# A change to a kernel

A Trainium2 kernel in raw Bass. Each change is traced through the code before it is run; then its result is given, and at the end why.

## The inputs

From the reference program:

~~~python
kernel_name = 'mk_decoder_preln_d1_seqx_r4_0ad0e3'
~~~

The reference program's inputs, by name, type and shape:

~~~text
x: float32 [8, 512, 256]
ctx_512: float32 [8, 512, 128]
L0_attn_W_qkv: float32 [768, 256]
L0_attn_b_qkv: float32 [768]
L0_attn_W_out: float32 [256, 256]
L0_attn_b_out: float32 [256]
L0_xattn_Wk: float32 [256, 256]
L0_xattn_bk: float32 [256]
L0_xattn_Wq: float32 [256, 256]
L0_xattn_bq: float32 [256]
L0_xattn_Wv: float32 [256, 256]
L0_xattn_bv: float32 [256]
L0_xattn_Wck: float32 [128, 256]
L0_xattn_bck: float32 [256]
L0_xattn_Wcq: float32 [256, 256]
L0_xattn_bcq: float32 [256]
L0_xattn_Wcv: float32 [128, 256]
L0_xattn_bcv: float32 [256]
L0_xattn_Wp: float32 [256, 256]
L0_xattn_bp: float32 [256]
L0_ffn_Wg: float32 [256, 16]
L0_ffn_w1: float32 [16, 256, 1024]
L0_ffn_w2: float32 [16, 1024, 256]
~~~

## The kernel

This version passes the check below. Parts that the changes do not touch are left out, as marked.

~~~python
from contextlib import ExitStack
import numpy as np
import concourse.bass as bass
from concourse import mybir
F32 = mybir.dt.float32
F16 = mybir.dt.float16
BF16 = mybir.dt.bfloat16
U32 = mybir.dt.uint32
ALU = mybir.AluOpType
ACT = mybir.ActivationFunctionType
AX_X = mybir.AxisListType.X
P = 128
NB, T, D, DC = 8, 512, 256, 128
H, HD = 16, 16
TT = T // P
FT = D // P
GH = 4
NG = H // GH
SLOTS = NG * TT * 2
S_UNITS = H * TT
RING_S = RING_K = 3
LEAD = 12
E, CAP, F = 16, NB * T // 16, 1024
FF = F // P
STACK = 96
MROWS = STACK + 2
MSCALE = 1024.0
SM_SCALE = HD ** -0.5
P_RING = 4
NEG = -1e30
LN_EPS = 1e-5
def q_from(kind, kt):
    return kt * P if kind == "B" else 0
class Body:
    def __init__(self, kind, prev, nxt, nx2, n, dn=0, route=False):
        self.kind, self.prev, self.nxt, self.nx2, self.route = kind, prev, nxt, nx2, route
        self.parity = n % 2
        self.fin = prev if prev in ("A", "C") else None
        self.n, self.dn = n, dn
        self.base, self.stride, self.i = {}, {}, 0
    def at(self, sem, k=0):
        return self.base[sem] + self.i * self.stride.get(sem, 0) + k if self.stride.get(sem, 0) \
            else self.base[sem] + k
    def batch(self, ahead=0):
        n = self.n + ahead
        if n < NB:
            return n + self.dn * self.i if self.dn else n
        b = (n - NB) // 2
        return b + (self.dn // 2) * self.i if self.dn else b
    def counts(self):
# ... lines 51 to 75 left out
        rope = 4 * int(self.nx2 == "A")
        for s in ("rope_in", "rope_cos", "rope_sin", "rope_out"):
            c[s] = rope
        c["swap_in"] = 32 * rope
# ... lines 80 to 89 left out
    def av(self, t):
        kind = self.kind if t >= 3 else self.prev
        if not kind:
            return None
        half = (t + 1) % 2
        unit = (t - 3 - half) % SLOTS
        first = q_from(kind, unit % 8 // 2)
        q0, q1 = max(first, half * T // 2), (half + 1) * T // 2
        return (t < 3, unit, q0, q1, q0 == first) if q0 < q1 else None
    def av_count(self, t):
        return sum(self.av(i) is not None for i in range(t + 1))
    def jobs(self):
        out = []
        if self.nxt:
            out += [(2, "v", 0), (4, "v", 1), (29, "negmax", 0)]
        if self.kind:
            out += [(5, "negmax", 1), (13, "negmax", 2), (21, "negmax", 3)]
        if self.nx2 in ("A", "B"):
            out += [(7, "xT", 0), (9, "xT", 1), (11, "proj", 0), (14, "proj", 1), (17, "proj", 2), (20, "proj", 3)]
        if self.nx2 == "C":
            out += [(7, "ctxT", 0), (9, "proj", 0), (11, "proj", 1), (14, "proj", 2), (17, "proj", 3)]
        if self.fin:
            out += [(23, "out", 0), (25, "out", 1)] if self.kind else [(6, "out", 0), (7, "out", 1)]
        if self.route:
            out += [(19, "zT", 0), (20, "zT", 1), (22, "logits", 0), (25, "count", 0)]
        return sorted(out, key=lambda j: j[0])
    def freed(self, idx):
        if idx < 0:
            return ("rope_in" if self.n < 0 else "negmax_rows" if self.kind else "route_dve"), 0
        _, name, j = self.jobs()[idx]
        if name == "proj":
            return ("rope_in" if self.nx2 == "A" else "lo_out"), j + 1
        if name == "negmax":
            return "negmax_rows", (j if j else 4) if self.kind else 1
        return {"xT": ("xT_out", j + 1), "ctxT": ("ctxT_out", 1), "zT": ("zT_out", j + 1), "v": ("v_out", 2 * j + 2),
                "out": ("x_out", j + 1), "logits": ("route_dve", 2),
                "count": ("route_dve", 12)}[name]
ROUTE_STEPS = 20
# ... lines 128 to 155 left out
def stretches(eng, blocks):
    for times, bodies in blocks:
        if times == 1:
            for b in bodies:
                yield b
        else:
            with eng.Fori(0, times) as i:
                for b in bodies:
                    b.i = i
                    yield b
                    b.i = 0
def need(eng, sem, value):
    if not isinstance(value, int) or value > 0:
        eng.wait_ge(sem, value)
def build(nc, a):
    blocks, total = plan()
    ctx = ExitStack()
    with ctx:
        def sb(name, shape, dt):
            return ctx.enter_context(nc.sbuf_tensor(name, shape, dt))
        def sem(name):
            return ctx.enter_context(nc.semaphore(name))
        parts_dram = nc.dram_tensor("parts_scratch", [2, 2, 2, D, T], F16).ap()
        recip_dram = nc.dram_tensor("recip_scratch", [H, T], F32).ap()
        rows_dram = nc.dram_tensor("rows_scratch", [E * CAP, D], F32).ap()
        expert_dram = nc.dram_tensor("expert_scratch", [E * CAP, D], F32).ap()
        psS = ctx.enter_context(nc.psum_tensor("psS", [P, RING_S, T], F32))
        psK = ctx.enter_context(nc.psum_tensor("psK", [P, RING_K, T], F32))
        psO = ctx.enter_context(nc.psum_tensor("psO", [P, T], F32))
        psM = ctx.enter_context(nc.psum_tensor("psM", [P, T], F32))
        X = sb("X", [P, NB, TT * D], F32)
        stack = sb("stack", [P, 2, 2, H * T], F16)
        probs = sb("probs", [P, P_RING, 2, T], F32)
        V = sb("V", [P, 2, TT, H * 2 * HD], F32)
        parts = sb("parts", [P, 2, FT, 2, T], F16)
        xn = sb("xn", [P, TT, D], F32)
        xT = sb("xT", [P, FT, T], F32)
        U = sb("U", [P, 2, T], F32)
# ... lines 194 to 198 left out
        wo1 = sb("wo1", [P, FT, D], F32)
        wx = sb("wx", [P, 4, FT, D], F32)
        wc = sb("wc", [P, 2, D], F32)
        wp = sb("wp", [P, FT, D], F32)
        wg = sb("wg", [P, FT, E], F32)
        shared = sb("shared", [P, 3072 + 1536], F32)
        rope_cs = shared[:, 0:1024].rearrange("p (s t) -> p s t", s=2)
        rope_x = shared[:, 1024:2048].rearrange("p (s t) -> p s t", s=2)
        rope_c = shared[:, 2048:2560]
        rope_s = shared[:, 2560:3072]
        wqkv = shared[:, 3072:4608].rearrange("p (k n) -> p k n", k=FT)
# ... lines 210 to 213 left out
        bias_v = sb("bias_v", [P, 3, D], F32)
        bias_o = sb("bias_o", [P, 2, D], F32)
        bias_qk = sb("bias_qk", [P, 6, FT], F32)
        consts = sb("consts", [P, 4 * P + TT * E], F32)
        ident = consts[:, 0:P]
        expert_no = consts[:, 4 * P:4 * P + TT * E]
        halves = sb("halves", [P, 4, P], BF16)
        ident_bf, mask_q, mask_k, tri = (halves[:, j, :] for j in range(4))
        ones_bf = sb("ones_bf", [P, P], BF16)
        ident_h = sb("ident_h", [P, P], F16)
# ... lines 224 to 238 left out
        w1_sb = [free0[:, 2048 * c:2048 * (c + 1)].rearrange("p (k f) -> p k f", k=FT) for c in range(2)]
        w2_sb = [free0[:, 4096 + 2048 * c:4096 + 2048 * (c + 1)].rearrange("p (k m) -> p k m", k=FF) for c in range(2)]
# ... lines 241 to 249 left out
        x0_in, x_in, w_in, w1_in0, cst_in = (sem(n) for n in ("x0_in", "x_in", "w_in", "w1_in0", "cst_in"))
        zeroed, rows_zero, stack_set0, stack_set1, cst_set, v_ones, misc_set = (
            sem(n) for n in ("zeroed", "rows_zero", "stack_set0", "stack_set1", "cst_set", "v_ones", "misc_set"))
        w1_in, w2_in, rows_in, eo_stored = ([sem(f"{n}_{c}") for c in range(2)]
                                            for n in ("w1_in", "w2_in", "rows_in", "eo_stored"))
# ... lines 255 to 258 left out
        def s_unit(b, t, j):
            u = 2 * (t + LEAD) + j
            later = u >= S_UNITS
            return later, u % S_UNITS, 2 * t + j if b.kind else 2 * t + j - 2 * (SLOTS - LEAD)
        def has_s(b, later):
            return b.nxt if later else b.kind
        def stack_of(parity, q_or_k):
            return stack[:, parity, q_or_k, :].rearrange("p (h t) -> p h t", h=H)
        def v_of(parity):
            return V[:, parity, :, :].rearrange("p k (h c) -> p k h c", h=H)
        def evacuated(b, t):
            if t == 2 and b.prev:
                return NG - 1
            return t // 8 - 1 if b.kind and t > 2 and t % 8 == 2 else None
        block = ctx.enter_context(nc.Block())
        @block.sync
        def _(sp):
            sp.dma_start(X[:, 0, :].rearrange("p (t d) -> p t d", t=TT),
                         a["x"][0].rearrange("(t p) d -> p t d", p=P)).then_inc(x0_in, 16)
            sp.dma_start(consts[:, :], a["consts"]).then_inc(cst_in, 16)
            sp.dma_start(wqkv, a["W_qkv_T"].rearrange("(k p) n -> p k n", p=P)).then_inc(w1_in0, 16)
            sp.dma_start(rope_cs, a["rope"].rearrange("s p t -> p s t")).then_inc(w1_in0, 16)
            for j, name in enumerate(("A_bq", "A_bk", "L0_xattn_bq", "L0_xattn_bk", "L0_xattn_bcq", "L0_xattn_bck")):
                src = a["L0_attn_b_qkv"][D * j:D * (j + 1)] if j < 2 else a[name]
                with nc.allow_non_contiguous_dma("a bias per feature, once"):
                    sp.dma_start(bias_qk[:, j, :], src.rearrange("(f p) -> p f", p=P)).then_inc(w1_in0, 16)
            for j, src in enumerate((a["L0_attn_b_qkv"][2 * D:3 * D], a["L0_xattn_bv"], a["L0_xattn_bcv"])):
                sp.dma_start(bias_v[:, j, :], src.rearrange("(o n) -> o n", o=1).to_broadcast([P, D])).then_inc(w1_in0, 16)
            for j, src in enumerate((a["L0_attn_b_out"], a["L0_xattn_bp"])):
                sp.dma_start(bias_o[:, j, :], src.rearrange("(o n) -> o n", o=1).to_broadcast([P, D])).then_inc(w1_in0, 16)
            for n in range(1, NB):
                sp.dma_start(X[:, n, :].rearrange("p (t d) -> p t d", t=TT),
                             a["x"][n].rearrange("(t p) d -> p t d", p=P)).then_inc(x_in, 16)
            sp.dma_start(wo1[:, :, :], a["W_out_T"].rearrange("(k p) n -> p k n", p=P)).then_inc(w_in, 16)
            for j, name in enumerate(("L0_xattn_Wq", "L0_xattn_Wk", "L0_xattn_Wv", "L0_xattn_Wcq")):
                sp.dma_start(wx[:, j, :, :], a[name].rearrange("(k p) n -> p k n", p=P)).then_inc(w_in, 16)
            sp.dma_start(wc[:, 0, :], a["L0_xattn_Wck"]).then_inc(w_in, 16)
            sp.dma_start(wc[:, 1, :], a["L0_xattn_Wcv"]).then_inc(w_in, 16)
            sp.dma_start(wp[:, :, :], a["L0_xattn_Wp"].rearrange("(k p) n -> p k n", p=P)).then_inc(w_in, 16)
            sp.dma_start(wg[:, :, :], a["L0_ffn_Wg"].rearrange("(k p) n -> p k n", p=P)).then_inc(w_in, 16)
            sp.wait_ge(zeroed, 1)
            for j in range(2):
                sp.dma_start(rows_dram.rearrange("(j p r) d -> j p (r d)", j=2, p=P)[j],
                             probs[:, :, :, :].rearrange("p r h t -> p (r h t)")).then_inc(rows_zero, 16)
            for b in stretches(sp, blocks):
                np_ = 1 - b.parity
                jobs = b.jobs()
                for t in range(SLOTS):
                    if t == 0 and b.nx2 == "C":
                        need(sp, s["ctxT_out"], b.at("ctxT_out"))
                        if b.n == 7:
                            sp.wait_ge(s["lo_out"], b.at("lo_out"))
                        sp.dma_start(ctx_sb, a["ctx"][bass.ds(b.batch(2), 1)].rearrange("o (t p) c -> p (o t) c", p=P)
                                     ).then_inc(s["ctx_in"], 16)
# ... lines 313 to 333 left out
                    if b.nxt and t == 2:
                        sp.wait_ge((stack_set0, stack_set1)[np_], 2)
                        sp.wait_ge(s["parts_stored"], b.at("parts_stored"))
                        for qk, slots in ((0, (0, 0, 1, 1)), (1, (0, 1, 0, 1))):
# ... lines 338 to 341 left out
                    for slot, name, j in jobs:
# ... lines 343 to 345 left out
                        if b.nx2 == "A" and t == slot:
                            sp.wait_ge(s["rope_in"], b.at("rope_in", j + 1))
                            for o in range(2):
                                sp.dma_start(rope_s[o::2, :], rope_x[1 - o::2, j % 2, :]).then_inc(s["swap_in"], 16)
                        if t == slot + (3 if b.nx2 == "A" else 1):
                            sp.wait_ge(s["lo_out"], b.at("lo_out", j + 1))
                            sp.dma_start(parts_dram[b.parity, qk, :, ft * P:(ft + 1) * P, :].rearrange("s p t -> p s t"),
                                         parts[:, qk, ft, :, :]).then_inc(s["parts_stored"], 16)
                    if b.n == 23 and t == 16:
                        for c in range(2):
                            sp.dma_start(w1_sb[c], a["L0_ffn_w1"][c].rearrange("(k p) f -> p k f", p=P)).then_inc(w1_in[c], 16)
                            sp.dma_start(w2_sb[c], a["L0_ffn_w2"][c].rearrange("(k p) m -> p k m", p=P)).then_inc(w2_in[c], 16)
            sp.wait_ge(s["scattered"], total["scattered"])
            def load_rows(e, c):
                sp.dma_start(rows_sb[c], rows_dram[bass.ds(e * CAP, CAP), :].rearrange("(s p) m -> p s m", p=P)
                             ).then_inc(rows_in[c], 16)
            def store_out(e, c):
                need(sp, y_out, e + 1)
                sp.dma_start(expert_dram[bass.ds(e * CAP, CAP), :].rearrange("(s p) m -> p s m", p=P), eo_sb[c]
                             ).then_inc(eo_stored[c], 16)
            for c in range(2):
                load_rows(c, c)
            with sp.Fori(0, E // 2 - 1) as i:
                for c in range(2):
                    need(sp, hid_done, (i * 2 + c + 1) * 4)
                    sp.dma_start(w1_sb[c], a["L0_ffn_w1"][bass.ds(i * 2 + 2 + c, 1)].rearrange("o (k p) f -> p (o k) f", p=P)
                                 ).then_inc(w1_in[c], 16)
# ... lines 373 to 375 left out
                    sp.dma_start(w2_sb[c], a["L0_ffn_w2"][bass.ds(i * 2 + 2 + c, 1)].rearrange("o (k p) m -> p (o k) m", p=P)
                                 ).then_inc(w2_in[c], 16)
# ... lines 378 to 380 left out
            for n in range(NB):
                sp.wait_ge(got_used, n * TT + TT)
                sp.dma_start(a["out"][n].rearrange("(t p) d -> p t d", p=P),
                             X[:, n, :].rearrange("p (t d) -> p t d", t=TT)).then_inc(out_stored, 16)
            sp.wait_ge(out_stored, 16 * NB)
        @block.tensor
        def _(pe):
            pe.wait_ge(cst_set, 7)
            pe.wait_ge(w1_in0, 16 * 13)
            for b in stretches(pe, blocks):
                np_ = 1 - b.parity
                jobs = b.jobs()
# ... lines 393 to 525 left out
            pe.wait_ge(s["av_out"], total["av_out"])
            def transpose_rows(c, loaded, free):
                pe.wait_ge(rows_in[c], loaded)
                need(pe, rowsT_out, free)
                for m in range(FT):
                    for st in range(2):
                        mm = nc.tensor.transpose(psR[c][:, m * CAP + st * P:m * CAP + (st + 1) * P],
                                                 rows_sb[c][:, st, m * P:(m + 1) * P], ident)
                mm.then_inc(rowsT_done, 1)
            def hidden(e, c, loaded):
                pe.wait_ge(w1_in[c], loaded)
                pe.wait_ge(rowsT_out, e + 1)
                for f2 in range(FF // 2):
                    need(pe, hid_out, e * 4 + f2 - 3)
                    for i in range(2):
                        f = 2 * f2 + i
                        for k in range(FT):
                            mm = nc.tensor.matmul(psH[f2][:, i * CAP:(i + 1) * CAP], w1_sb[c][:, k, f * P:(f + 1) * P],
                                                  rowsT[c][:, k, :], start=k == 0, stop=k == FT - 1)
                    mm.then_inc(hid_done, 1)
            def output(e, c, loaded, free):
                pe.wait_ge(w2_in[c], loaded)
                pe.wait_ge(hid_out, e * 4 + 4)
                need(pe, y_out, free)
                for st in range(2):
                    for f in range(FF):
                        mm = nc.tensor.matmul(psY[c][:, st * D:(st + 1) * D], hT[c][:, f, st * P:(st + 1) * P],
                                              w2_sb[c][:, f, :], start=f == 0, stop=f == FF - 1)
                mm.then_inc(y_done, 1)
# ... lines 555 to 574 left out
        def _(act):
            act.wait_ge(rows_zero, 32)
            act.wait_ge(w1_in0, 16 * 13)
            for b in stretches(act, blocks):
                np_ = 1 - b.parity
                jobs = b.jobs()
                for t in range(SLOTS):
                    g = evacuated(b, t)
                    if g is not None:
                        act.wait_ge(s["av_done"], b.at("av_done", b.av_count(t)))
                        if t == 2:
                            used = b.at("packed_1")
# ... lines 587 to 600 left out
                    for idx, (slot, name, j) in enumerate(jobs):
                        if slot == t and name in ("xT", "zT", "ctxT", "proj", "negmax"):
# ... lines 603 to 622 left out
                            else:
# ... lines 624 to 629 left out
                                nc.scalar.copy(mrows[:, :], psM[0:2 * GH, 0:T // 2].bitcast(F16)
                                               ).then_inc(s["negmax_rows"], 1)
                                act.wait_ge(s["negmax_rows"], b.at("negmax_rows", k))
                                par = b.parity if j else np_
                                for part in range(2):
                                    act.dma_start(stack_of(par, 0)[STACK + part:STACK + part + 1, GH * g:GH * (g + 1), :],
                                                  mrows[GH * part:GH * (part + 1), :]).then_inc(s[f"negmax_in_{g % 2}"], 16)
                        if name == "proj" and b.nx2 == "A" and t == slot + 2:
                            act.wait_ge(s["rope_out"], b.at("rope_out", j + 1))
                            if j == 0:
                                need(act, s["parts_stored"], b.at("parts_stored"))
                            nc.scalar.copy(parts[:, j % 2, j // 2, 0, :], rope_s).then_inc(s["hi_out"], 1)
                        if name == "logits" and slot == t:
                            act.wait_ge(s["route_dve"], b.at("route_dve", 2))
                            nc.scalar.activation(rt[:, 1, :], rt[:, 0, :], ACT.Exp).then_inc(s["route_exp"], 1)
            def out_rows(e, c):
                act.wait_ge(rowsT_done, e + 1)
                need(act, hid_done, e * 4 - 4)
                nc.scalar.copy(rowsT[c].rearrange("p m s -> p (m s)"), psR[c]).then_inc(rowsT_out, 1)
            def out_y(e, c, stored):
                act.wait_ge(y_done, e + 1)
                need(act, eo_stored[c], stored)
                nc.scalar.copy(eo_sb[c].rearrange("p s m -> p (s m)"), psY[c]).then_inc(y_out, 1)
            out_rows(0, 0)
            out_rows(1, 1)
# ... lines 655 to 666 left out
        def _(dve):
            nc.vector.memset(probs[:, :, :, :], 0.0).then_inc(zeroed, 1)
            nc.vector.memset(minus_half[:, :], -0.5).then_inc(misc_set, 1)
            nc.vector.memset(filled[:, :], 0.0).then_inc(misc_set, 1)
            dve.wait_ge(cst_in, 16)
            nc.vector.tensor_copy(ident_bf, ident).then_inc(cst_set, 1)
            nc.vector.tensor_copy(ident_h[:, :], ident).then_inc(cst_set, 1)
            for j, dst in ((1, mask_q), (2, mask_k), (3, tri)):
                nc.vector.tensor_copy(dst, consts[:, j * P:(j + 1) * P]).then_inc(cst_set, 1)
            nc.vector.memset(ones_bf[:, :], 1.0).then_inc(cst_set, 1)
            nc.vector.memset(V[:, :, :, :].rearrange("p a k (h c) -> p (a k) h c", h=H)[:, :, :, HD:2 * HD], 1.0
                             ).then_inc(cst_set, 1)
            dve.wait_ge(cst_set, 7)
            nc.vector.memset(stack[64:96, 0, :, :], 0.0).then_inc(stack_set0, 1)
            nc.vector.memset(stack[96:98, 0, 1, :], MSCALE).then_inc(stack_set0, 1)
            dve.wait_ge(w1_in0, 16 * 13)
            def layernorm(b, batch, t, first, k):
                if t in (first, first + 1):
                    for tt in range(2 * (t - first), 2 * (t - first) + 2):
                        o = nc.vector.bn_stats(stats[:, tt, :], X[:, bass.ds(batch, 1), tt * D:(tt + 1) * D].rearrange("p o d -> p (o d)"))
                if t == first + 1:
                    o.then_inc(s["bn_done"], 1)
                    need(dve, s["bn_done"], b.at("bn_done", k))
                    mean_e, ss_e, mean_o, ss_o = (stats[:, :, c] for c in (1, 2, 4, 5))
                    nc.vector.tensor_tensor(lnt[:, 0, :], mean_e, mean_o, ALU.add)
                    nc.vector.tensor_tensor(lnt[:, 1, :], mean_e, mean_o, ALU.subtract)
                    nc.vector.tensor_tensor(lnt[:, 2, :], ss_e, ss_o, ALU.add).then_inc(s["ln_step"], 1)
                    dve.wait_ge(s["ln_step"], b.at("ln_step", 3 * k - 2))
                    nc.vector.tensor_tensor(lnt[:, 3, :], lnt[:, 1, :], lnt[:, 1, :], ALU.mult).then_inc(s["ln_step"], 1)
                    nc.vector.tensor_scalar(lnt[:, 5, :], lnt[:, 0, :], 0.5, None, ALU.mult)
                    dve.wait_ge(s["ln_step"], b.at("ln_step", 3 * k - 1))
                    nc.vector.scalar_tensor_tensor(out=lnt[:, 4, :], in0=lnt[:, 3, :], scalar=D / 4.0, in1=lnt[:, 2, :],
                                                   op0=ALU.mult, op1=ALU.add).then_inc(s["ln_step"], 1)
                    dve.wait_ge(s["ln_step"], b.at("ln_step", 3 * k))
                    nc.vector.tensor_scalar(lnt[:, 6, :], lnt[:, 4, :], 1.0 / D, LN_EPS, ALU.mult, ALU.add
                                            ).then_inc(s["ln_var"], 1)
                if t in (first + 2, first + 3):
                    dve.wait_ge(s["ln_rstd"], b.at("ln_rstd", k))
                    need(dve, s["scattered"], b.at("scattered"))
                    need(dve, s["xT_out"], b.at("xT_out", 2 * (k - 1)))
                    for tt in range(2 * (t - first) - 4, 2 * (t - first) - 2):
                        o = nc.vector.tensor_scalar(xn[:, tt, :], X[:, bass.ds(batch, 1), tt * D:(tt + 1) * D].rearrange("p o d -> p (o d)"),
                                                    lnt[:, 5, tt:tt + 1], rstd[:, tt:tt + 1], ALU.subtract, ALU.mult)
                if t == first + 3:
                    o.then_inc(s["ln_out"], 1)
            for b in stretches(dve, blocks):
# ... lines 713 to 715 left out
                for t in range(SLOTS):
# ... lines 717 to 750 left out
                    if ln and t in range(3, 7):
                        if b.nx2 == "A" and t == 3:
                            dve.wait_ge(*((x0_in, 16) if b.n == -2 else (x_in, 16 * (NB - 1))))
                        layernorm(b, b.batch(2), t, 3, 1)
                    if b.n == -2 and t == 7:
                        nc.vector.memset(stack[64:96, 1, :, :], 0.0).then_inc(stack_set1, 1)
                        nc.vector.memset(stack[96:98, 1, 1, :], MSCALE).then_inc(stack_set1, 1)
                    for idx, (slot, name, j) in enumerate(jobs):
# ... lines 759 to 761 left out
                        if name == "proj" and b.nx2 != "A":
                            ft, qk = j // 2, j % 2
                            dve.wait_ge(s["hi_out"], b.at("hi_out", j + 1))
                            nc.vector.scalar_tensor_tensor(
                                out=parts[:, qk, ft, 1, :], in0=psM[:, :],
                                scalar=bias_qk[:, 2 * "ABC".index(b.nx2) + qk, ft:ft + 1], in1=parts[:, qk, ft, 0, :],
                                op0=ALU.add, op1=ALU.subtract).then_inc(s["lo_out"], 1)
                        elif name == "v":
                            dve.wait_ge(s["jobs_done"], done)
# ... lines 771 to 777 left out
                        elif name == "out":
                            dve.wait_ge(s["jobs_done"], done)
                            need(dve, s["x_bias"], b.at("x_bias", 0))
                            xs = X[:, bass.ds(b.batch(-1), 1), 2 * j * D:2 * (j + 1) * D].rearrange("p o d -> p (o d)")
                            nc.vector.tensor_tensor(xs, psM[:, :], xs, ALU.add).then_inc(s["x_out"], 1)
                    for slot, name, j in jobs:
                        if name == "proj" and b.nx2 == "A" and t == slot + 2:
                            dve.wait_ge(s["rope_sin"], b.at("rope_sin", j + 1))
                            nc.vector.tensor_tensor(rope_s, rope_s, rope_c, ALU.add).then_inc(s["rope_out"], 1)
# ... lines 787 to 789 left out
                        def chain(ins, k):
                            ins.then_inc(s["route_dve"], 1)
                            dve.wait_ge(s["route_dve"], b.at("route_dve", k))
                        def wide(j):
                            return rt[:, j, :].rearrange("p (t e) -> p t e", e=E)
                        def over(j):
                            return rs[:, j, :, None].to_broadcast([P, TT, E])
# ... lines 797 to 834 left out
            def relu(e, c):
                for f2 in range(FF // 2):
                    dve.wait_ge(hid_done, e * 4 + f2 + 1)
                    if f2 == 0:
                        need(dve, y_done, e - 1)
                    nc.vector.tensor_scalar(hT[c][:, 2 * f2:2 * f2 + 2, :].rearrange("p f s -> p (f s)"), psH[f2],
                                            0.0, None, ALU.max).then_inc(hid_out, 1)
# ... lines 842 to 854 left out
        def _(pool):
            pool.wait_ge(misc_set, 2)
            pool.wait_ge(w1_in0, 16 * 13)
            def rstd_of(b, k):
                need(pool, s["ln_var"], b.at("ln_var", k))
                nc.gpsimd.tensor_tensor(rstd[:, :], lnt[:, 6, :], minus_half[:, :], ALU.pow).then_inc(s["ln_rstd"], 1)
            for b in stretches(pool, blocks):
                jobs = b.jobs()
                ln = int(b.nx2 in ("A", "B"))
                for t in range(SLOTS):
# ... lines 865 to 871 left out
                    if t == 6 and b.prev:
# ... lines 873 to 876 left out
                        if b.prev == "C":
                            nc.gpsimd.tensor_tensor(packed[:, :, :], packed[:, :, :], recipB[:, :, :], ALU.mult
                                                    ).then_inc(s["attn_mul"], 1)
                            pool.wait_ge(s["attn_mul"], b.at("attn_mul", 1))
                            nc.gpsimd.tensor_tensor(attn[:, :, :], attn_b, packed[:, :, :], ALU.add
                                                    ).then_inc(s["attn_out"], 1)
# ... lines 883 to 886 left out
                    for slot, name, j in jobs:
                        if name == "proj" and b.nx2 == "A":
                            if t == slot + 1:
                                pool.wait_ge(s["rope_in"], b.at("rope_in", j + 1))
                                need(pool, s["rope_out"], b.at("rope_out", j))
                                nc.gpsimd.tensor_tensor(rope_c, rope_x[:, j % 2, :], rope_cs[:, 0, :], ALU.mult
                                                        ).then_inc(s["rope_cos"], 1)
                                pool.wait_ge(s["rope_cos"], b.at("rope_cos", j + 1))
                                pool.wait_ge(s["swap_in"], b.at("swap_in", 32 * (j + 1)))
                                nc.gpsimd.tensor_tensor(rope_s, rope_s, rope_cs[:, 1, :], ALU.mult
                                                        ).then_inc(s["rope_sin"], 1)
                            if t == slot + 2:
                                pool.wait_ge(s["hi_out"], b.at("hi_out", j + 1))
                                nc.gpsimd.tensor_tensor(parts[:, j % 2, j // 2, 1, :], rope_s, parts[:, j % 2, j // 2, 0, :],
                                                        ALU.subtract).then_inc(s["lo_out"], 1)
                    if b.route and t == 13:
                        rstd_of(b, ln + 1)
                    if b.route and t == 28:
                        pool.wait_ge(rows_zero, 32)
                        pool.wait_ge(s["index_out"], b.at("index_out", 1))
                        for tt in range(TT):
                            nc.gpsimd.indirect_dma_start(
# ... lines 909 to 921 left out
def _constants():
    i = np.arange(P)
    ident = np.eye(P, dtype=np.float32)
    mask_q = np.where(i[None, :] > i[:, None], np.float32(NEG), np.float32(0))
    mask_k = np.ascontiguousarray(mask_q.T)
    before = (i[:, None] < i[None, :]).astype(np.float32)
    number = np.tile(np.arange(E, dtype=np.float32), (P, TT))
    consts = np.concatenate([ident, mask_q, mask_k, before, number], axis=1)
# ... lines 930 to 933 left out
    rope = np.stack([np.cos(freqs)[:, col].T, np.sin(freqs)[:, col].T * np.where(i % 2, 1, -1)[:, None]]).astype(np.float32)
    return consts, np.ascontiguousarray(rope)
def kernel(**inputs):
# ... lines 937 to 941 left out
    consts, rope = _constants()
# ... lines 943 to 951 left out
    for name, v in arrays.items():
        feed[f"in_{name}_dram"] = v
        aps[name] = nc.dram_tensor(f"in_{name}_dram", v.shape, _mybir.dt.from_np(v.dtype), kind="ExternalInput").ap()
    aps["out"] = nc.dram_tensor("out_0_dram", (NB, T, D), _mybir.dt.from_np(_np.dtype("float32")), kind="ExternalOutput").ap()
# ... lines 956 to 959 left out
~~~

## The check

Each version is built for the chip and then run in the instruction-level simulator with its race detector on. The run must end, and the outputs must be finite and agree with the reference within bounds. A version can fail by a data race, a semaphore race, a deadlock, NaN or inf, wrong values, a read of memory that it has not written, or a refusal by the build. The simulator fills memory that was never written with NaN and refuses most reads of bytes that still belong to an earlier tile. The race detector takes semaphore waits and drains, with what follows from them, as order. Queue order serves between TensorE's matmuls and transposes, except in the row-tile case below; on another engine it does not order a compute instruction's write after an earlier compute instruction's read, whatever the distance. It also counts as data races, when nothing orders them, two engines on one PSUM bank and 32-partition quadrant, reads included; two matmuls from different row tiles of one tiling mode into one bank and quadrant; and two Pool instructions in which different Q7 cores both read or both write the same 16 partitions, the cores being counted from each operand's start partition. A wait on an engine's compute instruction covers its earlier compute instructions. Most reads of SBUF or PSUM bytes last written under another tensor's name are refused, padding included.

## Change 1, to the kernel above

~~~diff
--- before.py
+++ after.py
@@ -104,12 +104,15 @@
             out += [(2, "v", 0), (4, "v", 1), (29, "negmax", 0)]
         if self.kind:
             out += [(5, "negmax", 1), (13, "negmax", 2), (21, "negmax", 3)]
-        if self.nx2 in ("A", "B"):
+        if self.nx2 == "A":
+            out += [(7, "xT", 0), (8, "xT", 1)]
+            out += [((9 + 2 * j) if self.n < 0 else (10 + 5 * j), "proj", j) for j in range(4)]
+        if self.nx2 == "B":
             out += [(7, "xT", 0), (9, "xT", 1), (11, "proj", 0), (14, "proj", 1), (17, "proj", 2), (20, "proj", 3)]
         if self.nx2 == "C":
             out += [(7, "ctxT", 0), (9, "proj", 0), (11, "proj", 1), (14, "proj", 2), (17, "proj", 3)]
         if self.fin:
-            out += [(23, "out", 0), (25, "out", 1)] if self.kind else [(6, "out", 0), (7, "out", 1)]
+            out += [(23, "out", 0), (27, "out", 1)] if self.kind else [(6, "out", 0), (7, "out", 1)]
         if self.route:
             out += [(19, "zT", 0), (20, "zT", 1), (22, "logits", 0), (25, "count", 0)]
         return sorted(out, key=lambda j: j[0])
@@ -204,8 +207,8 @@
         shared = sb("shared", [P, 3072 + 1536], F32)
         rope_cs = shared[:, 0:1024].rearrange("p (s t) -> p s t", s=2)
         rope_x = shared[:, 1024:2048].rearrange("p (s t) -> p s t", s=2)
-        rope_c = shared[:, 2048:2560]
-        rope_s = shared[:, 2560:3072]
+        rope_s = shared[:, 2048:3072].rearrange("p (s t) -> p s t", s=2)
+        rope_c = xn[:, :, :].rearrange("p (s k) d -> p s (k d)", s=2)
         wqkv = shared[:, 3072:4608].rearrange("p (k n) -> p k n", k=FT)
         attn_b = shared[:, 0:1024].rearrange("p (f t) -> p f t", f=FT)
         ctx_sb = shared[:, 1024:1536].rearrange("p (t c) -> p t c", t=TT)
@@ -247,11 +250,12 @@
         psR = [psO[:, :], psM[:, :]]
         got = probs[:, :, :, :].rearrange("p r h t -> p r (h t)")
         s = {name: sem(name) for name in total}
-        x0_in, x_in, w_in, w1_in0, cst_in = (sem(n) for n in ("x0_in", "x_in", "w_in", "w1_in0", "cst_in"))
+        x0_in, x1_in, x_in, w_in, wqkv_in, bias_in, cst_in = (
+            sem(n) for n in ("x0_in", "x1_in", "x_in", "w_in", "wqkv_in", "bias_in", "cst_in"))
         zeroed, rows_zero, stack_set0, stack_set1, cst_set, v_ones, misc_set = (
             sem(n) for n in ("zeroed", "rows_zero", "stack_set0", "stack_set1", "cst_set", "v_ones", "misc_set"))
-        w1_in, w2_in, rows_in, eo_stored = ([sem(f"{n}_{c}") for c in range(2)]
-                                            for n in ("w1_in", "w2_in", "rows_in", "eo_stored"))
+        ew1_in, ew2_in, rows_in, eo_stored = ([sem(f"{n}_{c}") for c in range(2)]
+                                            for n in ("ew1_in", "ew2_in", "rows_in", "eo_stored"))
         rowsT_done, rowsT_out, hid_done, hid_out, y_done, y_out = (
             sem(n) for n in ("rowsT_done", "rowsT_out", "hid_done", "hid_out", "y_done", "y_out"))
         got_in = [sem(f"got_in_{c}") for c in range(P_RING)]
@@ -275,35 +279,34 @@
         def _(sp):
             sp.dma_start(X[:, 0, :].rearrange("p (t d) -> p t d", t=TT),
                          a["x"][0].rearrange("(t p) d -> p t d", p=P)).then_inc(x0_in, 16)
-            sp.dma_start(consts[:, :], a["consts"]).then_inc(cst_in, 16)
-            sp.dma_start(wqkv, a["W_qkv_T"].rearrange("(k p) n -> p k n", p=P)).then_inc(w1_in0, 16)
-            sp.dma_start(rope_cs, a["rope"].rearrange("s p t -> p s t")).then_inc(w1_in0, 16)
-            for j, name in enumerate(("A_bq", "A_bk", "L0_xattn_bq", "L0_xattn_bk", "L0_xattn_bcq", "L0_xattn_bck")):
-                src = a["L0_attn_b_qkv"][D * j:D * (j + 1)] if j < 2 else a[name]
-                with nc.allow_non_contiguous_dma("a bias per feature, once"):
-                    sp.dma_start(bias_qk[:, j, :], src.rearrange("(f p) -> p f", p=P)).then_inc(w1_in0, 16)
+            sp.dma_start(wqkv, a["W_qkv_T"].rearrange("(k p) n -> p k n", p=P)).then_inc(wqkv_in, 16)
+            for j, src in enumerate((a["L0_attn_b_out"], a["L0_xattn_bp"])):
+                sp.dma_start(bias_o[:, j, :], src.rearrange("(o n) -> o n", o=1).to_broadcast([P, D])).then_inc(bias_in, 16)
             for j, src in enumerate((a["L0_attn_b_qkv"][2 * D:3 * D], a["L0_xattn_bv"], a["L0_xattn_bcv"])):
-                sp.dma_start(bias_v[:, j, :], src.rearrange("(o n) -> o n", o=1).to_broadcast([P, D])).then_inc(w1_in0, 16)
-            for j, src in enumerate((a["L0_attn_b_out"], a["L0_xattn_bp"])):
-                sp.dma_start(bias_o[:, j, :], src.rearrange("(o n) -> o n", o=1).to_broadcast([P, D])).then_inc(w1_in0, 16)
-            for n in range(1, NB):
-                sp.dma_start(X[:, n, :].rearrange("p (t d) -> p t d", t=TT),
-                             a["x"][n].rearrange("(t p) d -> p t d", p=P)).then_inc(x_in, 16)
-            sp.dma_start(wo1[:, :, :], a["W_out_T"].rearrange("(k p) n -> p k n", p=P)).then_inc(w_in, 16)
-            for j, name in enumerate(("L0_xattn_Wq", "L0_xattn_Wk", "L0_xattn_Wv", "L0_xattn_Wcq")):
-                sp.dma_start(wx[:, j, :, :], a[name].rearrange("(k p) n -> p k n", p=P)).then_inc(w_in, 16)
-            sp.dma_start(wc[:, 0, :], a["L0_xattn_Wck"]).then_inc(w_in, 16)
-            sp.dma_start(wc[:, 1, :], a["L0_xattn_Wcv"]).then_inc(w_in, 16)
-            sp.dma_start(wp[:, :, :], a["L0_xattn_Wp"].rearrange("(k p) n -> p k n", p=P)).then_inc(w_in, 16)
-            sp.dma_start(wg[:, :, :], a["L0_ffn_Wg"].rearrange("(k p) n -> p k n", p=P)).then_inc(w_in, 16)
-            sp.wait_ge(zeroed, 1)
-            for j in range(2):
-                sp.dma_start(rows_dram.rearrange("(j p r) d -> j p (r d)", j=2, p=P)[j],
-                             probs[:, :, :, :].rearrange("p r h t -> p (r h t)")).then_inc(rows_zero, 16)
+                sp.dma_start(bias_v[:, j, :], src.rearrange("(o n) -> o n", o=1).to_broadcast([P, D])).then_inc(bias_in, 16)
+            sp.dma_start(X[:, 1, :].rearrange("p (t d) -> p t d", t=TT),
+                         a["x"][1].rearrange("(t p) d -> p t d", p=P)).then_inc(x1_in, 16)
+            def load_rest():
+                for n in range(2, NB):
+                    sp.dma_start(X[:, n, :].rearrange("p (t d) -> p t d", t=TT),
+                                 a["x"][n].rearrange("(t p) d -> p t d", p=P)).then_inc(x_in, 16)
+                sp.dma_start(wo1[:, :, :], a["W_out_T"].rearrange("(k p) n -> p k n", p=P)).then_inc(w_in, 16)
+                for j, name in enumerate(("L0_xattn_Wq", "L0_xattn_Wk", "L0_xattn_Wv", "L0_xattn_Wcq")):
+                    sp.dma_start(wx[:, j, :, :], a[name].rearrange("(k p) n -> p k n", p=P)).then_inc(w_in, 16)
+                sp.dma_start(wc[:, 0, :], a["L0_xattn_Wck"]).then_inc(w_in, 16)
+                sp.dma_start(wc[:, 1, :], a["L0_xattn_Wcv"]).then_inc(w_in, 16)
+                sp.dma_start(wp[:, :, :], a["L0_xattn_Wp"].rearrange("(k p) n -> p k n", p=P)).then_inc(w_in, 16)
+                sp.dma_start(wg[:, :, :], a["L0_ffn_Wg"].rearrange("(k p) n -> p k n", p=P)).then_inc(w_in, 16)
+                sp.wait_ge(zeroed, 1)
+                for j in range(2):
+                    sp.dma_start(rows_dram.rearrange("(j p r) d -> j p (r d)", j=2, p=P)[j],
+                                 probs[:, :, :, :].rearrange("p r h t -> p (r h t)")).then_inc(rows_zero, 16)
             for b in stretches(sp, blocks):
                 np_ = 1 - b.parity
                 jobs = b.jobs()
                 for t in range(SLOTS):
+                    if b.n == -1 and t == 20:
+                        load_rest()
                     if t == 0 and b.nx2 == "C":
                         need(sp, s["ctxT_out"], b.at("ctxT_out"))
                         if b.n == 7:
@@ -344,17 +347,19 @@
                             continue
                         ft, qk = j // 2, j % 2
                         if b.nx2 == "A" and t == slot:
+                            if b.n < 0:
+                                need(sp, s["lo_out"], b.at("lo_out", j - 1))
                             sp.wait_ge(s["rope_in"], b.at("rope_in", j + 1))
                             for o in range(2):
-                                sp.dma_start(rope_s[o::2, :], rope_x[1 - o::2, j % 2, :]).then_inc(s["swap_in"], 16)
-                        if t == slot + (3 if b.nx2 == "A" else 1):
+                                sp.dma_start(rope_s[o::2, j % 2, :], rope_x[1 - o::2, j % 2, :]).then_inc(s["swap_in"], 16)
+                        if t == slot + (5 if b.nx2 == "A" else 1):
                             sp.wait_ge(s["lo_out"], b.at("lo_out", j + 1))
                             sp.dma_start(parts_dram[b.parity, qk, :, ft * P:(ft + 1) * P, :].rearrange("s p t -> p s t"),
                                          parts[:, qk, ft, :, :]).then_inc(s["parts_stored"], 16)
                     if b.n == 23 and t == 16:
                         for c in range(2):
-                            sp.dma_start(w1_sb[c], a["L0_ffn_w1"][c].rearrange("(k p) f -> p k f", p=P)).then_inc(w1_in[c], 16)
-                            sp.dma_start(w2_sb[c], a["L0_ffn_w2"][c].rearrange("(k p) m -> p k m", p=P)).then_inc(w2_in[c], 16)
+                            sp.dma_start(w1_sb[c], a["L0_ffn_w1"][c].rearrange("(k p) f -> p k f", p=P)).then_inc(ew1_in[c], 16)
+                            sp.dma_start(w2_sb[c], a["L0_ffn_w2"][c].rearrange("(k p) m -> p k m", p=P)).then_inc(ew2_in[c], 16)
             sp.wait_ge(s["scattered"], total["scattered"])
             def load_rows(e, c):
                 sp.dma_start(rows_sb[c], rows_dram[bass.ds(e * CAP, CAP), :].rearrange("(s p) m -> p s m", p=P)
@@ -369,12 +374,12 @@
                 for c in range(2):
                     need(sp, hid_done, (i * 2 + c + 1) * 4)
                     sp.dma_start(w1_sb[c], a["L0_ffn_w1"][bass.ds(i * 2 + 2 + c, 1)].rearrange("o (k p) f -> p (o k) f", p=P)
-                                 ).then_inc(w1_in[c], 16)
+                                 ).then_inc(ew1_in[c], 16)
                     need(sp, rowsT_done, i * 2 + c + 1)
                     load_rows(i * 2 + 2 + c, c)
                     need(sp, y_done, i * 2 + c + 1)
                     sp.dma_start(w2_sb[c], a["L0_ffn_w2"][bass.ds(i * 2 + 2 + c, 1)].rearrange("o (k p) m -> p (o k) m", p=P)
-                                 ).then_inc(w2_in[c], 16)
+                                 ).then_inc(ew2_in[c], 16)
                     store_out(i * 2 + c, c)
             for c in range(2):
                 store_out(E - 2 + c, c)
@@ -385,10 +390,14 @@
             sp.wait_ge(out_stored, 16 * NB)
         @block.tensor
         def _(pe):
-            pe.wait_ge(cst_set, 7)
-            pe.wait_ge(w1_in0, 16 * 13)
+            pe.wait_ge(cst_in, 16)
+            pe.wait_ge(wqkv_in, 16 * 8)
             for b in stretches(pe, blocks):
                 np_ = 1 - b.parity
+                if b.n == -1:
+                    pe.wait_ge(cst_set, 6)
+                if b.n == 0:
+                    pe.wait_ge(v_ones, 1)
                 jobs = b.jobs()
                 for t in range(SLOTS):
                     av = b.av(t)
@@ -533,7 +542,7 @@
                                                  rows_sb[c][:, st, m * P:(m + 1) * P], ident)
                 mm.then_inc(rowsT_done, 1)
             def hidden(e, c, loaded):
-                pe.wait_ge(w1_in[c], loaded)
+                pe.wait_ge(ew1_in[c], loaded)
                 pe.wait_ge(rowsT_out, e + 1)
                 for f2 in range(FF // 2):
                     need(pe, hid_out, e * 4 + f2 - 3)
@@ -544,7 +553,7 @@
                                                   rowsT[c][:, k, :], start=k == 0, stop=k == FT - 1)
                     mm.then_inc(hid_done, 1)
             def output(e, c, loaded, free):
-                pe.wait_ge(w2_in[c], loaded)
+                pe.wait_ge(ew2_in[c], loaded)
                 pe.wait_ge(hid_out, e * 4 + 4)
                 need(pe, y_out, free)
                 for st in range(2):
@@ -573,10 +582,17 @@
             output(E - 1, 1, 16 * (E // 2), E - 2)
         @block.scalar
         def _(act):
-            act.wait_ge(rows_zero, 32)
-            act.wait_ge(w1_in0, 16 * 13)
+            act.dma_start(consts[:, :], a["consts"]).then_inc(cst_in, 16)
+            act.dma_start(rope_cs, a["rope"].rearrange("s p t -> p s t")).then_inc(wqkv_in, 16)
+            for j, name in enumerate(("A_bq", "A_bk", "L0_xattn_bq", "L0_xattn_bk", "L0_xattn_bcq", "L0_xattn_bck")):
+                src = a["L0_attn_b_qkv"][D * j:D * (j + 1)] if j < 2 else a[name]
+                with nc.allow_non_contiguous_dma("a bias per feature, once"):
+                    act.dma_start(bias_qk[:, j, :], src.rearrange("(f p) -> p f", p=P)).then_inc(wqkv_in, 16)
+            act.wait_ge(wqkv_in, 16 * 8)
             for b in stretches(act, blocks):
                 np_ = 1 - b.parity
+                if b.n == 0:
+                    act.wait_ge(rows_zero, 32)
                 jobs = b.jobs()
                 for t in range(SLOTS):
                     g = evacuated(b, t)
@@ -634,11 +650,11 @@
                                 for part in range(2):
                                     act.dma_start(stack_of(par, 0)[STACK + part:STACK + part + 1, GH * g:GH * (g + 1), :],
                                                   mrows[GH * part:GH * (part + 1), :]).then_inc(s[f"negmax_in_{g % 2}"], 16)
-                        if name == "proj" and b.nx2 == "A" and t == slot + 2:
+                        if name == "proj" and b.nx2 == "A" and t == slot + 4:
                             act.wait_ge(s["rope_out"], b.at("rope_out", j + 1))
                             if j == 0:
                                 need(act, s["parts_stored"], b.at("parts_stored"))
-                            nc.scalar.copy(parts[:, j % 2, j // 2, 0, :], rope_s).then_inc(s["hi_out"], 1)
+                            nc.scalar.copy(parts[:, j % 2, j // 2, 0, :], rope_s[:, j % 2, :]).then_inc(s["hi_out"], 1)
                         if name == "logits" and slot == t:
                             act.wait_ge(s["route_dve"], b.at("route_dve", 2))
                             nc.scalar.activation(rt[:, 1, :], rt[:, 0, :], ACT.Exp).then_inc(s["route_exp"], 1)
@@ -665,21 +681,13 @@
             out_y(E - 1, 1, 16 * (E // 2 - 1))
         @block.vector
         def _(dve):
-            nc.vector.memset(probs[:, :, :, :], 0.0).then_inc(zeroed, 1)
             nc.vector.memset(minus_half[:, :], -0.5).then_inc(misc_set, 1)
             nc.vector.memset(filled[:, :], 0.0).then_inc(misc_set, 1)
-            dve.wait_ge(cst_in, 16)
-            nc.vector.tensor_copy(ident_bf, ident).then_inc(cst_set, 1)
-            nc.vector.tensor_copy(ident_h[:, :], ident).then_inc(cst_set, 1)
-            for j, dst in ((1, mask_q), (2, mask_k), (3, tri)):
-                nc.vector.tensor_copy(dst, consts[:, j * P:(j + 1) * P]).then_inc(cst_set, 1)
-            nc.vector.memset(ones_bf[:, :], 1.0).then_inc(cst_set, 1)
-            nc.vector.memset(V[:, :, :, :].rearrange("p a k (h c) -> p (a k) h c", h=H)[:, :, :, HD:2 * HD], 1.0
-                             ).then_inc(cst_set, 1)
-            dve.wait_ge(cst_set, 7)
-            nc.vector.memset(stack[64:96, 0, :, :], 0.0).then_inc(stack_set0, 1)
-            nc.vector.memset(stack[96:98, 0, 1, :], MSCALE).then_inc(stack_set0, 1)
-            dve.wait_ge(w1_in0, 16 * 13)
+            def set_stack(par, done):
+                rows = stack[64:96, par, :, :].rearrange("p a n -> p (a n)").bitcast(F32)
+                nc.vector.memset(rows, 0.0).then_inc(done, 1)
+                pair = float(np.array([MSCALE, MSCALE], np.float16).view(np.float32)[0])
+                nc.vector.memset(stack[96:98, par, 1, :].bitcast(F32), pair).then_inc(done, 1)
             def layernorm(b, batch, t, first, k):
                 if t in (first, first + 1):
                     for tt in range(2 * (t - first), 2 * (t - first) + 2):
@@ -750,11 +758,28 @@
                         nc.vector.reciprocal(recip[:, :], sums[:, :]).then_inc(s["recip_done"], 1)
                     if ln and t in range(3, 7):
                         if b.nx2 == "A" and t == 3:
-                            dve.wait_ge(*((x0_in, 16) if b.n == -2 else (x_in, 16 * (NB - 1))))
+                            if b.n < 0:
+                                dve.wait_ge(*((x0_in, 16) if b.n == -2 else (x1_in, 16)))
+                            elif b.n == 0:
+                                dve.wait_ge(x_in, 16 * (NB - 2))
                         layernorm(b, b.batch(2), t, 3, 1)
                     if b.n == -2 and t == 7:
-                        nc.vector.memset(stack[64:96, 1, :, :], 0.0).then_inc(stack_set1, 1)
-                        nc.vector.memset(stack[96:98, 1, 1, :], MSCALE).then_inc(stack_set1, 1)
+                        dve.wait_ge(cst_in, 16)
+                        nc.vector.tensor_copy(ident_bf, ident).then_inc(cst_set, 1)
+                        nc.vector.tensor_copy(ident_h[:, :], ident).then_inc(cst_set, 1)
+                        for j, dst in ((1, mask_q), (2, mask_k), (3, tri)):
+                            nc.vector.tensor_copy(dst, consts[:, j * P:(j + 1) * P]).then_inc(cst_set, 1)
+                        nc.vector.memset(ones_bf[:, :], 1.0).then_inc(cst_set, 1)
+                        set_stack(0, stack_set0)
+                    if b.n == -1 and t == 0:
+                        dve.wait_ge(wqkv_in, 16 * 8)
+                        dve.wait_ge(bias_in, 16 * 5)
+                    if b.n == -1 and t == 19:
+                        nc.vector.memset(V[:, :, :, :].rearrange("p a k (h c) -> p (a k) h c", h=H)[:, :, :, HD:2 * HD], 1.0
+                                         ).then_inc(v_ones, 1)
+                        nc.vector.memset(probs[:, :, :, :], 0.0).then_inc(zeroed, 1)
+                    if b.n == 0 and t == 0:
+                        set_stack(1, stack_set1)
                     for idx, (slot, name, j) in enumerate(jobs):
                         if slot != t:
                             continue
@@ -781,9 +806,9 @@
                             xs = X[:, bass.ds(b.batch(-1), 1), 2 * j * D:2 * (j + 1) * D].rearrange("p o d -> p (o d)")
                             nc.vector.tensor_tensor(xs, psM[:, :], xs, ALU.add).then_inc(s["x_out"], 1)
                     for slot, name, j in jobs:
-                        if name == "proj" and b.nx2 == "A" and t == slot + 2:
+                        if name == "proj" and b.nx2 == "A" and t == slot + 3:
                             dve.wait_ge(s["rope_sin"], b.at("rope_sin", j + 1))
-                            nc.vector.tensor_tensor(rope_s, rope_s, rope_c, ALU.add).then_inc(s["rope_out"], 1)
+                            nc.vector.tensor_tensor(rope_s[:, j % 2, :], rope_s[:, j % 2, :], rope_c[:, j % 2, :], ALU.add).then_inc(s["rope_out"], 1)
                     if b.route:
                         layernorm(b, b.batch(-1) if b.kind is None else b.batch(-2), t, 12, ln + 1)
                         step = [2 * 0]
@@ -854,7 +879,8 @@
         @block.gpsimd
         def _(pool):
             pool.wait_ge(misc_set, 2)
-            pool.wait_ge(w1_in0, 16 * 13)
+            pool.wait_ge(wqkv_in, 16 * 8)
+            pool.wait_ge(bias_in, 16 * 5)
             def rstd_of(b, k):
                 need(pool, s["ln_var"], b.at("ln_var", k))
                 nc.gpsimd.tensor_tensor(rstd[:, :], lnt[:, 6, :], minus_half[:, :], ALU.pow).then_inc(s["ln_rstd"], 1)
@@ -888,16 +914,17 @@
                         if name == "proj" and b.nx2 == "A":
                             if t == slot + 1:
                                 pool.wait_ge(s["rope_in"], b.at("rope_in", j + 1))
-                                need(pool, s["rope_out"], b.at("rope_out", j))
-                                nc.gpsimd.tensor_tensor(rope_c, rope_x[:, j % 2, :], rope_cs[:, 0, :], ALU.mult
+                                if j > 1 or b.n < 0:
+                                    need(pool, s["rope_out"], b.at("rope_out", j - 1))
+                                nc.gpsimd.tensor_tensor(rope_c[:, j % 2, :], rope_x[:, j % 2, :], rope_cs[:, 0, :], ALU.mult
                                                         ).then_inc(s["rope_cos"], 1)
                                 pool.wait_ge(s["rope_cos"], b.at("rope_cos", j + 1))
                                 pool.wait_ge(s["swap_in"], b.at("swap_in", 32 * (j + 1)))
-                                nc.gpsimd.tensor_tensor(rope_s, rope_s, rope_cs[:, 1, :], ALU.mult
+                                nc.gpsimd.tensor_tensor(rope_s[:, j % 2, :], rope_s[:, j % 2, :], rope_cs[:, 1, :], ALU.mult
                                                         ).then_inc(s["rope_sin"], 1)
-                            if t == slot + 2:
+                            if t == slot + 4:
                                 pool.wait_ge(s["hi_out"], b.at("hi_out", j + 1))
-                                nc.gpsimd.tensor_tensor(parts[:, j % 2, j // 2, 1, :], rope_s, parts[:, j % 2, j // 2, 0, :],
+                                nc.gpsimd.tensor_tensor(parts[:, j % 2, j // 2, 1, :], rope_s[:, j % 2, :], parts[:, j % 2, j // 2, 0, :],
                                                         ALU.subtract).then_inc(s["lo_out"], 1)
                     if b.route and t == 13:
                         rstd_of(b, ln + 1)
~~~

### Trace

1. Hunks in order.
- jobs(): for nx2 "A", xT goes to slots 7, 8; proj to 9, 11, 13, 15 (n<0) or 10, 15, 20, 25. "out" 1 moves from 25 to 27.
- shared: rope_s becomes [P,2,T] over 2048:3072, and rope_c becomes a [P,2,T] view of xn.
- Semaphores: w1_in0 is split into wqkv_in and bias_in; x1_in is new; w1_in/w2_in become ew1_in/ew2_in.
- sync: loads are reordered, with load_rest() at n=-1, t=20; swap DMAs write rope_s[j%2], and stores sit at slot+5.
- tensor: waits cst_in and wqkv_in, then cst_set 6 at n=-1 and v_ones at n=0.
- scalar: loads consts, rope and bias_qk; the rows_zero wait is at n=0; the hi copy is at slot+4.
- vector: setup is spread over bodies -2, -1 and 0; set_stack writes through F32 views; the rope add is at slot+3.
- gpsimd: waits wqkv_in and bias_in; rope_c/rope_s use halves; lo is at slot+4.

2. Load counts. wqkv_in gets one from sync (wqkv), one for rope_cs and six for bias_qk: 8, matching `16 * 8`. bias_in gets 2+3=5, matching `16 * 5`. x_in gets n=2..7, six, matching `16 * (NB - 2)`. cst_set gets 2+3+1=6. Each wait asks for the full total, so completion order inside a group does not matter.

3. Does anyone read setup data too early? In body -2 the tensor engine uses ident after cst_in. Masks are read no earlier than S units begin (2*(t+12) >= 64, so t=20 of n=-1), after cst_set 6. V's ones are first read by av in body 0, after v_ones. The vector engine takes its biases from n=-1 on, after both waits at t=0. minus_half and filled were covered by the old cst_set wait; the ln_step waits of body -2 now cover those earlier vector writes.

4. set_stack: stack[64:96, par] has 2*8192 F16 values, 8192 F32 words; stack[96:98, par, 1] has 4096 words. The pair 0x64006400 is a finite F32 value, and both starts are even-sized and aligned. Sync at t=2 waits stack_set0 in body -1 (parity 1, np_ 0), set at n=-2 t=7, and stack_set1 in body 0, set at n=0 t=0. Body 0 has prev None while later A bodies have prev A, so it is not one of a repeated group. Closed.

5. Can load_rest block everything? It waits zeroed, issued by vector at n=-1 t=19. Before that, vector needs rope_sin(4) at t=18, pool needs swap 3 from sync at t=15, and sync needs lo_out(2), from pool at t=15, which needs hi_out(2), from scalar at t=15, after rope_out(2) at vector t=14. Pool made sin for j=1 at t=12. No cycle. Scalar writes probs behind the rows_zero wait of body 0; the exact first exp line is left out, though s_unit lets only S units run ahead.

6. rope_c over xn: pool's first write follows rope_in(1), which follows the first projection, and so the transposes of xn on the tensor engine. The next body's vector write of xn waits ln_rstd; pool issued that after passing hi_out(4), which scalar issued after rope_out(4). The read of rope_c is ordered before the write. Route bodies, whose layernorm uses xn at t=14, 15, do not have nx2 "A". Closed.

7. rope_s half reuse. For n>=0, sync at slot_j first handles job j-1 at slot+5, with slots five apart, and waits lo_out(j). For n<0 it waits `b.at("lo_out", j - 1)`, so job j-2, the last user of that half, is finished. In body -1, j=0 and 1 follow the stores of body -2 up to lo_out(4). Memory is ordered.

8. Is the swap_in count still exact? Each job issues two DMAs, `.then_inc(s["swap_in"], 16)` each, and pool waits `b.at("swap_in", 32 * (j + 1))`. Body -2, base 0: sync at t=9 issues swap 0, which should bring the semaphore to 32. At t=11, job 1: lo_out at 0 is no wait at all, then rope_in(2), then two more DMAs on swap_in. Pool's wait for 32 can now be met by increments from swap 1 if swap 1 can be issued before swap 0 has landed.

9. What could hold rope_in(2) until swap 0 is done? The tensor engine needs rope_in(1) to reuse psM, which scalar's evacuation gives; swap 0 is not involved. Scalar's hi copy for job 0 waits rope_out(1), which would imply swap 0, but it now sits at slot+4 = 13, after the evacuation of job 1 at t=11. Before the change it sat at slot+2, ahead of the next evacuation at slot+3, and sync's store wait lo_out at slot+3 came before the next swap. Both links are gone for n<0. Part of scalar's proj branch is left out; rope_x alternates on j%2, so job 1 writes the other half and memory safety asks for no such wait.

10. Later trips for n<0. Job 2 at t=13 waits lo_out(1), which proves swap 0 landed but says nothing of swap 1; pool's wait for 64 can be filled in part by swap 2. Job 3 at t=15 repeats this with swap 2. Body -1 has the same pattern. For n>=0, lo_out(j) precedes swap j and only one pair is in flight.

11. Does queue order rescue it? The Trainium skill's DMA page says completion is not FIFO per issuing engine, and that two DMAs in flight on one semaphore can let a wait pass before the earlier has fully landed. Each half-partition DMA contributes its own engine increments, so a value of 32 does not identify swap 0. If the wait passed early, pool's read of rope_s would race too, but the ambiguous increment is the cause.

12. "out" 1 at 27: if a route body has this job, "count" at 25 now precedes it, so the tensor engine at 27 would need route_dve 12. The vector step that supplies it is in left-out lines; if it ran at 27 or later it would block. index_out is wanted by pool at 28, which suggests earlier. Not decidable here, and later in the run than body -2.

13. Weighing: start-up counts, stack, xn reuse and rope_s reuse all close. The swap_in wait in body -2 has two unordered DMA pairs behind it, met at the very first rope jobs. The residual doubt is a left-out scalar wait that would chain job j-1's swap to rope_in. The forecast is a semaphore race on swap_in, between pool's wait for 32 and the increments of swap 1.

Verdict before the run: it fails with a semaphore race (chance of passing: 27 in 100).

### Result

The version failed with a semaphore race.

~~~text
SemaphoreRace: SP (I-64) increments semaphore 132:swap_in from 32 to 48 and is not ordered after Pool (I-15107)'s wait for it >= 32, which can be met by SP (I-61) (incremented it to 16), SP (I-62) (incremented it to 32) and also by SP (I-62) (incremented it to 32) and this update: on hardware the wait may pass after either.
~~~

## Trying a fix

Step 8 found it: I-61 and I-62 are job 0's swaps, I-64 the first of job 1, and I-15107 Pool's wait for 32. Before each later pair of the `b.n < 0` bodies, sync must await the earlier pairs' full `swap_in` count, even with the `lo_out` wait loosened.

~~~diff
--- before.py
+++ after.py
@@ -350,4 +350,5 @@
                             if b.n < 0:
                                 need(sp, s["lo_out"], b.at("lo_out", j - 1))
+                                need(sp, s["swap_in"], b.at("swap_in", 32 * j))
                             sp.wait_ge(s["rope_in"], b.at("rope_in", j + 1))
                             for o in range(2):
~~~

Each later pair is now issued after every increment that Pool's earlier wait counted, so none can stand in for them. Jobs 2 and 3 and body -1 get the same order. The new wait needs only DMAs already issued, so it adds no cycle, and no count changes. The remaining doubt is a fault hidden later, chiefly `out` moved to slot 27, if it comes behind `count`, whose vector steps are left out. Chance of passing: 76 in 100.

The patched version passed the check.

The pass confirms that awaiting the earlier pairs' full count cures the fault; the patched version was not run on a chip. "must await" is too strong: one semaphore per half would also separate the counts. Of the pairs in each `b.n < 0` body, only job 1's lacked the order. SP's `lo_out` waits already place the other pairs after Pool's earlier waits, so for them the new wait is redundant. The wait gives up the overlap of job 0's and job 1's transfers in the `b.n < 0` bodies and keeps the rest of the change. The doubt about `out` at slot 27 did not come true.

## Why change 1 failed

The message reports a breach of this rule: a wait must not be reachable by a later increment that is ordered neither after it nor after those it counted. Before the change, SP handled job 0's store at slot 14, with its wait for `lo_out` 1, ahead of job 1's swap.

A chip could be harmed: early completions of a second DMA could let Pool read stale `rope_s`. The failing version was not run on one.

The trace in hindsight. Step 8 decided it, down to the count of 32 and the empty `lo_out` wait; step 9 supplied the lost order and step 11 the DMA rule. Step 10 is false for jobs 2 and 3. Pool issues `lo_out` 1 at slot 13, after its wait for 64 at slot 12, and `lo_out` 2 at slot 15, after its wait for 96 at slot 14. The swaps of jobs 2 and 3, which wait for these, were therefore ordered after Pool's waits already. Step 10's remark on body -1 holds for jobs 0 and 1 alone. Step 9 left a possible chain in the left-out scalar lines open; the message shows that none orders the pair. The second doubt, step 12's "out" 1 at slot 27, stands unchanged in the patched version, which passed, so it does not block there. Step 5's claim of no cycle through `load_rest` is likewise borne out. Step 4's remark on body 0 not being repeated, and step 6's on route bodies, rested on the left-out `plan`.

To carry over. When a change lets more DMAs be in flight at once, check whether they share one counting semaphore. If they do, check that each later increment is ordered after the earlier wait or after the increments which that wait counts. Evaluate the guarding wait for the first jobs, where its value can be 0 or already reached and hold nothing back.
